# A change to a kernel

A Trainium2 kernel in raw Bass. Each change is traced through the code before it is run; then its result is given, and at the end why.

## The inputs

From the reference program:

~~~python
kernel_name = 'mk_gps_d1_gnn_r8_d510b8'
~~~

The reference program's inputs, by name, type and shape:

~~~text
x: float32 [2500, 512]
src: int32 [42500]
dst: int32 [42500]
edge_type_8: int32 [42500]
L0_gnn_W_self: float32 [512, 512]
L0_gnn_b_self: float32 [512]
L0_gnn_W_rel: float32 [16, 512, 512]
L0_gnn_b_rel: float32 [16, 512]
L0_mix_qkv_w: float32 [1536, 512]
L0_mix_qkv_b: float32 [1536]
L0_mix_out_w: float32 [512, 512]
L0_mix_out_b: float32 [512]
L0_mix_ln_gamma: float32 [512]
L0_mix_ln_beta: float32 [512]
L0_ffn_Ins_tk: float32 [1, 16, 512]
L0_ffn_gate_w: float32 [512, 8]
L0_ffn_expert_w: float32 [8, 512, 512]
L0_ffn_expert_b: float32 [8, 512]
L0_ffn_gamma_w: float32 [8, 512]
L0_ffn_beta_w: float32 [8, 512, 512]
L0_ffn_rmod_w: float32 [512, 8]
~~~

## The kernel

This version passes the check below. Parts that the changes do not touch are left out, as marked.

~~~python
from contextlib import ExitStack
import concourse.bass as bass
from concourse import mybir
F32 = mybir.dt.float32
F32R = mybir.dt.float32r
I32 = mybir.dt.int32
ALU = mybir.AluOpType
ACT = mybir.ActivationFunctionType
AX = mybir.AxisListType
P = 128
N = 2500
NT = 20
NPAD = NT * P
D = 512
KC = D // P
R = 8
NREL = 2 * R
E = 42500
ECOL = E // P
ETAIL = E - ECOL * P
EC = ECOL + 1
MC = 2 * EC
ST = (MC * P - NT) // (2 * P) + NT
GT = 2 * ST
IT = 44
SPI = ST // IT
SCH = 9
NX = 8
NI = 16
EPS = 1e-5
EPSN = 1e-8
HB = 4
GB = 8
assert SPI * IT == ST and MC % (2 * SCH) == 0
SELF, WQ, WK, WV, WO, WX = 16, 17, 18, 19, 20, 21
def build(nc, x, src, dst, et, w_all, b_all, gam_col, bet_col, insT, gate, rmod, gamw, betw, out,
          h_d, xn_d, z_d, tab_d):
    with ExitStack() as ctx:
        def sb(name, shape, dt=F32):
            return ctx.enter_context(nc.sbuf_tensor(name, shape, dt))
        sems = {}
        def sem(name):
            if name not in sems:
                sems[name] = ctx.enter_context(nc.semaphore(name))
            return sems[name]
# ... lines 46 to 48 left out
        with nc.sbuf_tensor("Wh", [P, 2, KC, D], F32R) as Wh, nc.sbuf_tensor("Wl", [P, 2, KC, D], F32R) as Wl:
            pass
        UM = sb("UM", [P, 16, D])
        G = sb("G", [P, GB, D])
        with nc.sbuf_tensor("sph", [P, 2, D], F32R) as sph, nc.sbuf_tensor("spl", [P, 2, D], F32R) as spl:
            pass
        msg = sb("msg", [P, 4 * D], I32)
        HS = sb("HS", [P, HB, D])
# ... lines 57 to 65 left out
        idxr = sb("idxr", [P, 2, 8], I32)
        scr_i = sb("scr_i", [P, 2, SCH], I32)
        scr_v = sb("scr_v", [P, 2, SCH, 2], I32)
        stn = sb("stn", [P, 5, 6])
        mv = sb("mv", [P, NT, 2])
# ... lines 71 to 97 left out
        psb = [ctx.enter_context(nc.psum_tensor(f"ps{i}", [P, D], F32)) for i in range(8)]
# ... lines 99 to 106 left out
        gf = G[:, :, :].rearrange("p a b -> p (a b)")
        bk, msk, scn, pos, tmp = (gf[:, i * MC:(i + 1) * MC] for i in range(5))
        spf = gf[:, 5 * MC:5 * MC + 2 * ST]
        eI = UM[:, 12:14, :].rearrange("p a b -> p (a b)").bitcast(I32)[:, 0:3 * EC].rearrange("p (a b) -> p a b", a=3)
        pay = msg[:, 0:2 * MC].rearrange("p (t c) -> p t c", c=2)
        adr = msg[:, 2 * MC:3 * MC]
        loc = tbl[:, :, :].bitcast(F32)
        def xt(T, k, i):
            return T[:, k * NPAD + i * P:k * NPAD + (i + 1) * P]
        def xt3(T, i):
            return T[:, :].rearrange("p (k n) -> p k n", k=KC)[:, :, i * P:(i + 1) * P]
        def mw(T, q, k):
            return T[:, (q * KC + k) * D:(q * KC + k + 1) * D]
        def mx(T, s, k):
            o = 4 * KC * D + s * D + k * P
            return T[:, o:o + P]
        def mxs(T, s):
            o = 4 * KC * D + s * D
            return T[:, o:o + D]
        def rc(i):
            return rt[:, 8 + i % 2, :]
        def at(i):
            return acc[:, i * D:(i + 1) * D]
        S = sem
        CE = HB
        wsrc = w_all.rearrange("m (k p) n -> (m k) p n", p=P)
        class Chain:
            def __init__(self, eng, name):
                self.eng, self.sem, self.n, self.base = eng, sem(name), 0, 0
            def __call__(self, ins):
                ins.then_inc(self.sem, 1)
                self.n += 1
                self.eng.wait_ge(self.sem, self.base + self.n)
            def enter(self, i, per):
                self.n0, self.per, self.keep = self.n, per, self.base
                self.base = self.base + i * per
            def leave(self, steps):
                assert self.n - self.n0 == self.per, (self.n - self.n0, self.per)
                self.base = self.keep
                self.n = self.n0 + steps * self.per
        def load_w(sp, q, k):
            sp.wait_ge(S("w_lo"), 4 * q + k + 1)
            row = wsrc[4 * q + k] if isinstance(q, int) else wsrc[bass.ds(4 * q + k, 1)].rearrange("a p n -> (a p) n")
            sp.dma_start(Wraw[:, k % 2, :], row).then_inc(S(f"w_raw{k % 2}"), 16)
        def hi_w(act, q, k, dst):
            act.wait_ge(S(f"w_raw{k % 2}"), 16 * (2 * q + k // 2 + 1))
            act.activation(dst, Wraw[:, k % 2, :], ACT.Copy).then_inc(S("w_hi"), 1)
        def lo_w(dve, q, k, dst, hi):
            dve.wait_ge(S("w_hi"), 4 * q + k + 1)
            dve.tensor_tensor(dst, Wraw[:, k % 2, :], hi.bitcast(F32), ALU.subtract).then_inc(S("w_lo"), 1)
        block = ctx.enter_context(nc.Block())
        @block.sync
        def _(sp):
# ... lines 160 to 182 left out
            for g in range(4):
                sp.wait_ge(S("xn_ok"), g + 1)
                sp.dma_start(xn_d[5 * g * P:(5 * g + 5) * P, :].rearrange("(i p) d -> p i d", p=P),
                             acc[:, 5 * g * D:(5 * g + 5) * D].rearrange("p (i d) -> p i d", d=D)).then_inc(S("xn_out"), 16)
            def h_matrix(m, par):
                for k in range(2):
                    load_w(sp, m + 1, k)
                sp.wait_ge(S("h_ev"), CE + 20 * m)
                sp.dma_start(brd[:, 1 - par, :], b_all[bass.ds(m + 1, 1), :].to_broadcast([P, D])).then_inc(S(f"b_in{1 - par}"), 16)
                for i in range(NT):
                    sp.wait_ge(S("h_ev"), CE + 20 * m + i + 1)
                    sp.dma_start(h_d[bass.ds((m * NT + i) * P, P), :], HS[:, i % HB, :]).then_inc(S(f"h_out{i % HB}"), 16)
                    if i in (6, 12):
                        load_w(sp, m + 1, 2 + (i == 12))
            with sp.Fori(0, NREL // 2) as j:
                h_matrix(2 * j, 0)
                h_matrix(2 * j + 1, 1)
            for h in range(2):
                sp.wait_ge(S(f"sc{h}"), 16 * SCH * (MC // SCH // 2))
            sp.dma_start(tbl[:, :, :].rearrange("p t c -> p (t c)"), tab_d.rearrange("(p t) c -> p (t c)", p=P)).then_inc(S("t_in"), 16)
            for q in range(4):
                for k in range(KC):
                    load_w(sp, WQ + q, k)
            sp.wait_ge(S("h_ev"), CE + 20 * (NREL + 1))
            for j, m in enumerate((WK, WV)):
                sp.dma_start(brd[:, j, :], b_all[m:m + 1, :].to_broadcast([P, D])).then_inc(S("mb_in"), 16)
            sp.wait_ge(S("xn_out"), 64)
            with sp.Fori(0, NT) as i:
                sp.wait_ge(S("m_tr"), i)
                sp.dma_start(zb, xn_d[bass.ds(i * P, P), :]).then_inc(S("z_in"), 16)
            sp.dma_start(eb[0:NX, :], b_all[WX:WX + NX, :]).then_inc(S("eb_in"), 16)
            with sp.Fori(0, NX * KC // 2) as c:
                for h in range(2):
                    sp.wait_ge(S("bw_used"), 2 * c + h + 1)
                    sp.dma_start(bw[:, h, :], betw[bass.ds((2 * c + h) * P, P), :]).then_inc(S(f"bw_in{h}"), 16)
            sp.wait_ge(S("m_v"), NT)
            for j, m in enumerate((WQ, WO)):
                sp.dma_start(brd[:, j, :], b_all[m:m + 1, :].to_broadcast([P, D])).then_inc(S("mb_in"), 16)
            with sp.Fori(0, NT - 1) as i:
                sp.wait_ge(S("m_y"), i)
                sp.dma_start(zb, xn_d[bass.ds(i * P, P), :]).then_inc(S("z_in"), 16)
                sp.dma_start(xb, x[bass.ds(i * P, P), :]).then_inc(S("xb_in"), 16)
                sp.wait_ge(S("m_y"), i + 1)
                sp.dma_start(z_d[bass.ds(i * P, P), :], kt).then_inc(S("z_out"), 16)
            i = NT - 1
            sp.wait_ge(S("m_y"), i)
            sp.dma_start(zb, xn_d[i * P:NPAD, :]).then_inc(S("z_in"), 16)
            sp.dma_start(xb[0:N - i * P, :], x[i * P:N, :]).then_inc(S("xb_in"), 16)
            sp.wait_ge(S("m_y"), i + 1)
            sp.dma_start(z_d[i * P:NPAD, :], kt).then_inc(S("z_out"), 16)
            sp.wait_ge(S("z_out"), 16 * NT)
            for k in range(2):
                load_w(sp, WX, k)
            for i in range(HB):
                sp.dma_start(HS[:, i % HB, :], z_d[i * P:(i + 1) * P, :]).then_inc(S(f"f_in{i % HB}"), 16)
            for k in range(2, KC):
                load_w(sp, WX, k)
            for k in range(2):
                load_w(sp, WX + 1, k)
            for i in range(HB, NT):
                sp.wait_ge(S("f_x1"), i - HB + 1)
                sp.dma_start(HS[:, i % HB, :], z_d[i * P:(i + 1) * P, :]).then_inc(S(f"f_in{i % HB}"), 16)
                if i in (11, 16):
                    load_w(sp, WX + 1, 2 + (i == 16))
            with sp.Fori(0, NX - 2) as e:
                for k in range(KC):
                    load_w(sp, WX + 2 + e, k)
# ... lines 250 to 255 left out
        def _(pool):
            ch = Chain(pool, "pool_ch")
            def waited():
                pool.sem_inc(S("pool_waited"), 1)
            pool.memset(eI[:, 0:2, ECOL:EC], NPAD - 1).then_inc(S("e_dummy"), 2)
            pool.memset(eI[:, 2:3, ECOL:EC], 0).then_inc(S("e_dummy"), 1)
# ... lines 262 to 282 left out
            ch(pool.memset(tri8[:], 1.0))
            pool.affine_select(out=tri8[:], in_=tri8[:], compare_op=ALU.is_gt, fill=0.0, base=0,
                               pattern=[[1, NX], [-1, NX]], channel_multiplier=0)
            ch(pool.memset(id8[:], 0.0))
            pool.affine_select(out=id8[:], in_=id8[:], compare_op=ALU.not_equal, fill=1.0, base=0,
                               pattern=[[1, NX], [-1, NX]], channel_multiplier=0).then_inc(S("k_tri"), 1)
            for g in range(4):
                pool.wait_ge(S("ve"), g + 1)
                pool.tensor_tensor(rs[:, 5 * g:5 * g + 5], ve[:, 5 * g:5 * g + 5], mhalf[:, 0:5], ALU.pow).then_inc(S("rs"), 1)
            pool.wait_ge(S("adr"), 1)
            pool.wait_ge(S("t_init"), 16)
            with pool.Fori(0, MC // SCH // 2) as j:
                ch.enter(j, 2)
                for h in range(2):
                    c = (2 * j + h) * SCH
                    pool.wait_ge(S(f"sc{h}"), 16 * SCH * j)
                    waited()
                    pool.tensor_copy(scr_i[:, h, :], adr[:, bass.ds(c, SCH)])
                    ch(pool.tensor_copy(scr_v[:, h, :, :], pay[:, bass.ds(c, SCH), :]))
                    waited()
                    for u in range(SCH):
                        pool.indirect_dma_start(
                            out=tab_d, out_offset=bass.IndirectOffsetOnAxis(ap=scr_i[:, h, u:u + 1], axis=0),
                            in_=scr_v[:, h, u, :], in_offset=None).then_inc(S(f"sc{h}"), 16)
                ch.leave(MC // SCH // 2)
            pool.wait_ge(S("ve2"), 1)
            pool.tensor_tensor(rs2[:], ve2[:], mhalf[:], ALU.pow).then_inc(S("rs2"), 1)
            pool.wait_ge(S("t_in"), 16)
            for h in range(HB):
                pool.wait_ge(S(f"h_out{h}"), 16 * NREL * NT // HB)
            with pool.Fori(0, IT) as it:
                ch.enter(it, 2)
                for h in range(2):
                    for u in range(GB):
                        pool.wait_ge(S(f"g_in{u}"), 16 * (2 * it + h))
                    waited()
                    ch(pool.tensor_copy(idxr[:, h, :], tbl[:, bass.ds(16 * it + 8 * h, 8), 0]))
                    for u in range(GB):
                        s = 4 * h + u // 2
                        pool.wait_ge(S("st_pe" if u % 2 else "st_lo"), SPI * it + s + 1)
                        waited()
                        pool.indirect_dma_start(
                            out=G[:, u, :], out_offset=None, in_=h_d,
                            in_offset=bass.IndirectOffsetOnAxis(ap=idxr[:, h, u:u + 1], axis=0)).then_inc(S(f"g_in{u}"), 16)
                ch.leave(IT)
            for i in range(NT):
                pool.wait_ge(S("f_ve"), i + 1)
                pool.tensor_tensor(rs[:, i:i + 1], ve[:, i:i + 1], mhalf[:, 0:1], ALU.pow).then_inc(S("f_rs"), 1)
        @block.scalar
        def _(act):
            ch = Chain(act, "act_ch")
            def w_half(q, par, ks=range(KC)):
                for k in ks:
                    hi_w(act, q, k, Wh[:, par, k, :])
            for i in range(NT):
                act.wait_ge(S("t_pe"), i + 1)
                act.activation(xt3(xTh, i), psb[4 + i % 2][:].rearrange("p (k c) -> p k c", k=KC), ACT.Copy).then_inc(S("t_hi"), 1)
                if i in (4, 8, 12, 16):
                    w_half(0, 0, [i // 4 - 1])
            with act.Fori(0, NREL // 2) as j:
                for par in range(2):
                    act.wait_ge(S("h_pe"), NT * (2 * j + par))
                    w_half(2 * j + par + 1, 1 - par)
            act.wait_ge(S("h_pe"), NT * (NREL + 1))
            for q in range(4):
                for k in range(KC):
                    hi_w(act, WQ + q, k, mw(xTh, q, k))
            def st_step(it, s):
                st = SPI * it + s
                act.wait_ge(S(f"g_in{2 * (s % 4)}"), 16 * (2 * it + s // 4 + 1))
                act.wait_ge(S("st_pe"), st + 3)
                act.activation(sph[:, s % 2, :], G[:, 2 * (s % 4), :], ACT.Copy).then_inc(S("st_hi"), 1)
            def xm_part(i, used):
                act.wait_ge(S("m_tr"), i + 1)
                act.wait_ge(S("m_lo"), i)
                for k in range(KC):
                    xa = act.activation(xmf[:, k * P:(k + 1) * P], psb[4][:, k * P:(k + 1) * P], ACT.Identity,
                                        bias=bcol[:, k:k + 1], scale=gcol[:, k:k + 1])
                ch(xa)
                act.wait_ge(S(used), i)
                act.activation(mxs(xTh, 0), xmf, ACT.Copy).then_inc(S("m_hi"), 1)
            def elu_part(i):
                act.wait_ge(S("m_k2"), i + 1)
                b = vbias[:, bass.ds(i, 1)]
                act.activation(kE, kt, ACT.Exp, bias=b)
                act.activation(kR, kt, ACT.Relu, bias=b).then_inc(S("m_e"), 1)
            act.wait_ge(S("c_in"), 96)
            act.wait_ge(S("k_tri"), 1)
            with act.Fori(0, NT) as it:
                ch.enter(it, 1)
                for s in range(SPI):
                    if s == 2:
                        xm_part(it, "m_p1")
                    if s == 7:
                        elu_part(it)
                    st_step(it, s)
                ch.leave(NT)
            with act.Fori(0, IT - 2 * NT) as jt:
                for s in range(SPI):
                    st_step(NT + jt, s)
            act.wait_ge(S("m_p1"), NT)
            with act.Fori(0, NT) as jt:
                ch.enter(jt, 1)
                it = IT - NT + jt
                i = NT + jt
                for s in range(SPI):
                    if s == 1:
                        xm_part(i, "m_k")
                    if s == 4:
                        act.wait_ge(S("m_k2"), i + 1)
                        act.activation(kE, kt, ACT.Exp)
                        act.activation(kR, kt, ACT.Relu).then_inc(S("m_e"), 1)
                    if s == 5:
                        act.wait_ge(S("q_tr"), jt + 1)
                        act.activation(zz, psb[4][:], ACT.Copy).then_inc(S("q_t"), 1)
                    if s == 7:
                        act.wait_ge(S("o_f"), jt + 1)
                        act.activation(mxs(xTh, 1), xmf, ACT.Copy).then_inc(S("o_hi"), 1)
                    st_step(it, s)
                ch.leave(NT)
            act.wait_ge(S("z_out"), 16 * NT)
            act.wait_ge(S("m_y"), NT)
            act.wait_ge(S("bb_ok"), 1)
            w_half(WX, 0)
            for i in range(NT):
                act.wait_ge(S("f_tr"), i + 1)
                act.activation(xt3(xTh, i), psb[4 + i % 2][:].rearrange("p (k c) -> p k c", k=KC), ACT.Copy).then_inc(S("f_hi"), 1)
                act.wait_ge(S("f_lg"), i + 1)
                act.activation(rt[:, 2, :], rt[:, 0, :], ACT.Exp, bias=rt[:, 1, 0:1], accum_out=rt[:, 1, 1:2]).then_inc(S("f_ex"), 1)
                if i % 5 == 4:
                    w_half(WX + 1, 1, [i // 5])
            for e in range(2, NX):
                act.wait_ge(S("x_pe"), NT * (e - 1))
                w_half(WX + e, e % 2)
        @block.tensor
        def _(pe):
            def three(ps, lh, ll, rh, rl, first=True, last=True):
                for k in range(KC):
                    a = pe.matmul(ps, lh(k), rh(k), start=(first and k == 0), stop=False)
                    a = pe.matmul(ps, lh(k), rl(k), start=False, stop=False)
                    a = pe.matmul(ps, ll(k), rh(k), start=False, stop=(last and k == KC - 1))
                return a
# ... lines 425 to 437 left out
            pe.wait_ge(S("t_lo"), NT)
            def h_matrix(m, par):
                pe.wait_ge(S("w_lo"), 2 + 4 * (m + 1))
                for i in range(NT):
                    pe.wait_ge(S("h_ev"), 20 * m + i + 1)
                    three(psb[i % HB][:], lambda k: xt(xTh, k, i), lambda k: xt(xTl, k, i),
                          lambda k: Wh[:, par, k, :], lambda k: Wl[:, par, k, :]).then_inc(S("h_pe"), 1)
            with pe.Fori(0, NREL // 2) as j:
                h_matrix(2 * j, 0)
                h_matrix(2 * j + 1, 1)
            h_matrix(NREL, 0)
            def st_step(it, s):
                st = SPI * it + s
                pe.wait_ge(S("st_ev"), st + 1)
                pe.wait_ge(S("st_lo"), 4 + st + 1)
                ps = psb[s % 2][:]
                pe.matmul(ps, ohr[:, s % 2, :], sph[:, s % 2, :], start=True, stop=False)
                pe.matmul(ps, ohr[:, s % 2, :], spl[:, s % 2, :], start=False, stop=False)
                u = 2 * (s % 4) + 1
                pe.wait_ge(S(f"g_in{u}"), 16 * (2 * it + s // 4 + 1))
                pe.matmul(ps, ohf[:, s % 2, :], G[:, u, :], start=False, stop=True).then_inc(S("st_pe"), 1)
            def xm_tr(i):
                pe.wait_ge(S("m_z"), i + 1)
                pe.wait_ge(S("m_hi"), i)
                for k in range(KC):
                    a = pe.transpose(psb[4][:, k * P:(k + 1) * P], zz[:, k * P:(k + 1) * P], ident[:])
                a.then_inc(S("m_tr"), 1)
            def proj(ps, s, q, name):
                three(ps, lambda k: mx(xTh, s, k), lambda k: mx(xTl, s, k),
                      lambda k: mw(xTh, q, k), lambda k: mw(xTl, q, k)).then_inc(S(name), 1)
            pe.wait_ge(S("h_ev"), CE + 20 * (NREL + 1))
            pe.wait_ge(S("zeros"), 1)
            for b in (5, 6):
                pe.matmul(psb[b][:], ltri[:], UM[:, 15, :], start=True, stop=False, skip_group_check=True)
            with pe.Fori(0, NT) as it:
                for s in range(SPI):
                    if s == 1:
                        xm_tr(it)
                    if s == 5:
                        pe.wait_ge(S("w_lo"), 2 + 4 * WX)
                        pe.wait_ge(S("m_lo"), it + 1)
                        pe.wait_ge(S("m_v"), it)
                        proj(psb[2][:], 0, 1, "m_k")
                        proj(psb[3][:], 0, 2, "m_p1")
                    st_step(it, s)
                pe.wait_ge(S("m_k3"), it + 1)
                for k in range(KC):
                    c = slice(k * P, (k + 1) * P)
                    pe.matmul(psb[5][:, c], kt[:, c], vt[:, c], start=False, stop=False, skip_group_check=True)
                    a = pe.matmul(psb[6][:, c], kt[:, c], ones[:], start=False, stop=False, skip_group_check=True)
                a.then_inc(S("m_kv"), 1)
            pe.wait_ge(S("ib_ok"), 1)
            pe.wait_ge(S("m_v"), NT)
            for k in range(KC):
                pe.matmul(psb[2][:, 0:2 * NX], isb[:, k, :], rmg[:, k, NX:3 * NX], start=(k == 0), stop=(k == KC - 1))
            for k in range(KC):
                a = pe.matmul(psb[3][0:NX, 0:2], rmg[:, k, 2 * NX:3 * NX], isb[:, k, 0:2], start=(k == 0), stop=(k == KC - 1))
            a.then_inc(S("rg_pe"), 1)
            pe.matmul(psb[7][0:NX, :], ltri[:, 0:NX], UM[:, 15, :], start=True, stop=False, skip_group_check=True)
            with pe.Fori(0, IT - 2 * NT) as jt:
                pe.wait_ge(S("ib_e"), jt + 1)
                for s in range(SPI):
                    pe.wait_ge(S(f"bw_in{s % 2}"), 16 * (SPI // 2 * jt + s // 2 + 1))
                    pe.matmul(psb[7][0:NX, :], ibr[:, s, :], bw[:, s % 2, :],
                              start=False, stop=False, skip_group_check=True).then_inc(S("bw_used"), 1)
                    st_step(NT + jt, s)
            pe.wait_ge(S("rg_ok"), 1)
            with pe.Fori(0, NT) as jt:
                it = IT - NT + jt
                i = NT + jt
                for s in range(SPI):
                    if s == 0:
                        xm_tr(i)
                    if s == 3:
                        pe.wait_ge(S("m_lo"), i + 1)
                        pe.wait_ge(S("m_k2"), i)
                        proj(psb[2][:], 0, 0, "m_k")
                    if s == 5:
                        pe.wait_ge(S("m_k3"), i + 1)
                        for k in range(KC):
                            a = pe.transpose(psb[4][:, k * P:(k + 1) * P], kt[:, k * P:(k + 1) * P], ident[:])
                        a.then_inc(S("q_tr"), 1)
                    if s == 6:
                        pe.wait_ge(S("kvs_ok"), 1)
                        pe.wait_ge(S("q_t"), jt + 1)
                        pe.wait_ge(S("o_f"), jt)
                        for k in range(KC):
                            c = slice(k * P, (k + 1) * P)
                            pe.matmul(psb[5][:, c], kvs[:, k, 0:P], zz[:, c], start=(k == 0), stop=(k == KC - 1), skip_group_check=True)
                            a = pe.matmul(psb[6][:, c], kvs[:, k, P:2 * P], zz[:, c], start=(k == 0), stop=(k == KC - 1), skip_group_check=True)
                        a.then_inc(S("o_pe"), 1)
                    st_step(it, s)
                pe.wait_ge(S("o_lo"), jt + 1)
                pe.wait_ge(S("m_y"), jt)
                proj(psb[3][:], 1, 3, "o_p")
            pe.wait_ge(S("m_y"), NT)
            pe.wait_ge(S("st_ev"), 2 + ST)
            pe.wait_ge(S("bb_ok"), 1)
            def expert(e, par, pre=None):
                pe.wait_ge(S("w_lo"), 2 + 4 * (WX + e + 1))
                for i in range(NT):
                    if pre:
                        pre(i)
                    pe.wait_ge(S("x_ev"), NT * e + i + 1)
                    three(psb[i % HB][:], lambda k: xt(xTh, k, i), lambda k: xt(xTl, k, i),
                          lambda k: Wh[:, par, k, :], lambda k: Wl[:, par, k, :]).then_inc(S("x_pe"), 1)
            def tr(i):
                pe.wait_ge(S("f_z"), i + 1)
                if i >= 2:
                    pe.wait_ge(S("f_lo"), i - 1)
                for k in range(KC):
                    a = pe.transpose(psb[4 + i % 2][:, k * P:(k + 1) * P], G[:, i % 2, k * P:(k + 1) * P], ident[:])
                a.then_inc(S("f_tr"), 1)
            def gate_i(i):
                pe.wait_ge(S("f_lo"), i + 1)
                if i >= 1:
                    pe.wait_ge(S("f_lg"), i)
                three(psb[6][:, 0:NX], lambda k: xt(xTh, k, i), lambda k: xt(xTl, k, i),
                      lambda k: gth[:, k, :], lambda k: gtl[:, k, :]).then_inc(S("f_gt"), 1)
            def bias_i(i):
                pe.wait_ge(S("f_c"), i + 1)
                if i >= 1:
                    pe.wait_ge(S("f_b2"), i)
                pe.transpose(psb[7][0:NX, 0:P], rc(i), ident[:]).then_inc(S("f_c1"), 1)
                pe.wait_ge(S("f_ct"), i + 1)
                pe.matmul(psb[7][:], cT[0:NX, 0:P], bb[0:NX, :], start=True, stop=True).then_inc(S("f_b"), 1)
            tr(0)
            def pre(i):
                if i + 1 < NT:
                    tr(i + 1)
                gate_i(i)
                if i >= 1:
                    bias_i(i - 1)
            expert(0, 0, pre)
            bias_i(NT - 1)
            with pe.Fori(0, (NX - 2) // 2) as j:
                expert(2 * j + 1, 1)
                expert(2 * j + 2, 0)
            expert(NX - 1, 1)
        @block.vector
        def _(dve):
            ch = Chain(dve, "dve_ch")
            dve.sem_inc(S("h_ev"), HB)
            dve.sem_inc(S("x_ev"), HB)
            dve.sem_inc(S("w_lo"), 2)
            dve.sem_inc(S("st_ev"), 2)
            dve.sem_inc(S("st_lo"), 4)
            dve.sem_inc(S("bw_used"), 2)
            dve.sem_inc(S("st_pe"), 4)
            dve.wait_ge(S("e_in"), 96)
            T = eI[:, 0:2, :].rearrange("p a b -> p (a b)")
            ti = tmp.bitcast(I32)
            ch(dve.tensor_scalar(ti, T, 7, None, ALU.arith_shift_right))
            ch(dve.tensor_copy(bk, ti))
            dve.tensor_scalar(pay[:, 0:MC, 1], T, P - 1, None, ALU.bitwise_and)
            for b in range(NT):
                dve.tensor_scalar(msk, bk, float(b), None, ALU.is_equal, ALU.add, accum_out=cnt[:, b:b + 1]).then_inc(S("cnt"), 1)
                dve.wait_ge(S("cnt"), b + 1)
            dve.scalar_tensor_tensor(pay[:, 0:EC, 0], eI[:, 2, :], float(NPAD), eI[:, 1, :], ALU.mult, ALU.add)
            ch(dve.tensor_scalar(ti[:, 0:EC], eI[:, 2, :], float(NPAD), float(R * NPAD), ALU.mult, ALU.add))
            dve.tensor_tensor(pay[:, EC:MC, 0], ti[:, 0:EC], eI[:, 0, :], ALU.add)
            ch(dve.memset(pos, 0.0))
            def stats(mvt, g):
                for i in range(5 * g, 5 * g + 5):
                    a = dve.bn_stats(stn[:, i - 5 * g, :], at(i))
                ch(a)
                for i in range(5 * g, 5 * g + 5):
                    a = dve.bn_aggr(mvt[:, i, :], stn[:, i - 5 * g, :])
                ch(a)
            def norm(g):
                dve.wait_ge(S("rs"), g + 1)
                for i in range(5 * g, 5 * g + 5):
                    a = dve.tensor_scalar(at(i), at(i), mv[:, i, 0:1], rs[:, i:i + 1], ALU.subtract, ALU.mult)
                a.then_inc(S("xn_ok"), 1)
# ... lines 612 to 651 left out
                    k = i // 4 - 1
                    lo_w(dve, 0, k, Wl[:, 0, k, :], Wh[:, 0, k, :])
            def h_matrix(j, par, nxt=True, between=None):
                m = 2 * j + par
                dve.wait_ge(S(f"b_in{par}"), 16 * (j + 1))
                for i in range(NT):
                    if between:
                        for _ in range(4):
                            op = next(between, None)
                            if op:
                                op()
                    dve.wait_ge(S("h_pe"), 20 * m + i + 1)
                    if nxt:
                        dve.wait_ge(S(f"h_out{i % HB}"), 16 * (5 * m + i // HB))
                    dst = HS[:, i % HB, :] if nxt else at(i)
                    dve.tensor_tensor(dst, psb[i % HB][:], brd[:, par, :], ALU.add).then_inc(S("h_ev"), 1)
                    if nxt and i % 5 == 3:
                        lo_w(dve, m + 1, i // 5, Wl[:, 1 - par, i // 5, :], Wh[:, 1 - par, i // 5, :])
            dve.wait_ge(S("t_init"), 16)
            ops = sort_ops()
            h_matrix(0, 0, between=ops)
            h_matrix(0, 1, between=ops)
            assert next(ops, None) is None
            with dve.Fori(1, NREL // 2) as mj:
                h_matrix(mj, 0)
                h_matrix(mj, 1)
            dve.wait_ge(S("xn_out"), 64)
            h_matrix(NREL // 2, 0, nxt=False)
            for q in range(4):
                for k in range(KC):
# ... lines 682 to 688 left out
            def st_step(it, s):
                st = SPI * it + s
                dve.wait_ge(S("st_pe"), st + 3)
                dve.tensor_scalar(ohr[:, s % 2, :], iotaf[:], loc[:, bass.ds(2 * st, 1), 1], None, ALU.is_equal)
                dve.tensor_scalar(ohf[:, s % 2, :], iotaf[:], loc[:, bass.ds(2 * st + 1, 1), 1], None, ALU.is_equal)
                dve.wait_ge(S("st_hi"), st + 1)
                dve.tensor_tensor(spl[:, s % 2, :], G[:, 2 * (s % 4), :], sph[:, s % 2, :].bitcast(F32),
                                  ALU.subtract).then_inc(S("st_lo"), 1)
            def st_add(it, s):
                st = SPI * it + s
                col = dve.value_load(stoff[0:1, bass.ds(st, 1)], min_val=0, max_val=(NT - 1) * D)
                dve.wait_ge(S("st_pe"), 4 + st + 1)
                dve.wait_ge(S("st_ev"), 2 + st)
                dve.tensor_tensor(acc[:, bass.ds(col, D)], psb[s % 2][:], acc[:, bass.ds(col, D)], ALU.add).then_inc(S("st_ev"), 1)
            def z_part(i, tile):
                dve.wait_ge(S("z_in"), 16 * (i + 1))
                dve.tensor_scalar(zz, zb, mv2[:, bass.ds(tile, 1), 0], rs2[:, bass.ds(tile, 1)],
                                  ALU.subtract, ALU.mult).then_inc(S("m_z"), 1)
            def xm_lo(i):
                dve.wait_ge(S("m_hi"), i + 1)
                dve.tensor_tensor(mxs(xTl, 0), xmf, mxs(xTh, 0).bitcast(F32), ALU.subtract).then_inc(S("m_lo"), 1)
            def agg(it, hooks):
                for s in range(SPI):
                    if s in hooks:
                        hooks[s]()
                    st_step(it, s)
                    if s:
                        st_add(it, s - 1)
                if "end" in hooks:
                    hooks["end"]()
                st_add(it, SPI - 1)
                if "post" in hooks:
                    hooks["post"]()
            with dve.Fori(0, NT) as it:
                def kv_in():
                    dve.wait_ge(S("m_k"), it + 1)
                    dve.wait_ge(S("m_kv"), it)
                    dve.tensor_tensor(kt, psb[2][:], brd[:, 0, :], ALU.add).then_inc(S("m_k2"), 1)
                    dve.wait_ge(S("m_p1"), it + 1)
                    dve.tensor_tensor(vt, psb[3][:], brd[:, 1, :], ALU.add).then_inc(S("m_v"), 1)
                def kp():
                    dve.wait_ge(S("m_e"), it + 1)
                    dve.scalar_tensor_tensor(kt, kE, 1.0, kR, ALU.min, ALU.add).then_inc(S("m_k3"), 1)
                agg(it, {0: lambda: z_part(it, it), 4: lambda: xm_lo(it), 6: kv_in, "end": kp})
            dve.wait_ge(S("m_kv"), NT)
            ch(dve.memset(kvs[:, :, :], 0.0))
            for h in range(2):
                r = slice(64 * h, 64 * h + 64)
                for half, b in ((0, 5), (1, 6)):
                    a = dve.tensor_copy(kvs[r, :, half * P + 64 * h:half * P + 64 * h + 64],
                                        psb[b][r, :].rearrange("p (k c) -> p k c", k=KC)[:, :, 64 * h:64 * h + 64])
            a.then_inc(S("kvs_ok"), 1)
            ch(dve.tensor_reduce(isum[:], ins_s[:], AX.X, ALU.add))
            ch(dve.tensor_scalar(isum[:], isum[:], 1.0 / NI, None, ALU.mult))
            for k in range(KC):
                a = dve.tensor_scalar(isb[:, k, :], ones[:], isum[:, k:k + 1], None, ALU.mult)
# ... lines 745 to 749 left out
            dve.tensor_copy(g8[:], psb[3][0:NX, 0:2]).then_inc(S("rg_ok"), 1)
            with dve.Fori(0, IT - 2 * NT) as jt:
                dve.wait_ge(S("bw_used"), 2 + SPI * jt)
                for s in range(SPI):
                    a = dve.tensor_scalar(ibr[:, s, :], id8[:, bass.ds(2 * jt + s // KC, 1), :].rearrange("p a e -> p (a e)"),
                                          isum[:, s % KC:s % KC + 1], None, ALU.mult)
                a.then_inc(S("ib_e"), 1)
                agg(NT + jt, {})
            dve.wait_ge(S("mb_in"), 64)
            with dve.Fori(0, NT) as jt:
                ch.enter(jt, 4)
                i = NT + jt
                def q_in():
                    dve.wait_ge(S("m_k"), i + 1)
                    dve.wait_ge(S("z_out"), 16 * jt)
                    dve.tensor_tensor(kt, psb[2][:], brd[:, 0, :], ALU.add).then_inc(S("m_k2"), 1)
                def qp():
                    dve.wait_ge(S("m_e"), i + 1)
                    dve.scalar_tensor_tensor(kt, kE, 1.0, kR, ALU.min, ALU.add).then_inc(S("m_k3"), 1)
                def o_f():
                    dve.wait_ge(S("o_pe"), jt + 1)
                    ch(dve.tensor_scalar(kR, psb[6][:], EPSN, None, ALU.add))
                    ch(dve.reciprocal(kR, kR))
                    dve.tensor_tensor(xmf, psb[5][:], kR, ALU.mult).then_inc(S("o_f"), 1)
                def o_lo():
                    dve.wait_ge(S("o_hi"), jt + 1)
                    dve.tensor_tensor(mxs(xTl, 1), xmf, mxs(xTh, 1).bitcast(F32), ALU.subtract).then_inc(S("o_lo"), 1)
                def y():
                    dve.wait_ge(S("o_p"), jt + 1)
                    ch(dve.tensor_tensor(kt, psb[3][:], brd[:, 1, :], ALU.add))
                    ch(dve.tensor_tensor(kt, kt, zb, ALU.add))
                    dve.wait_ge(S("xb_in"), 16 * (jt + 1))
                    dve.tensor_tensor(kt, kt, xb, ALU.add).then_inc(S("m_y"), 1)
                agg(IT - NT + jt, {0: lambda: z_part(i, jt), 2: lambda: xm_lo(i), 4: q_in, 5: qp, 7: o_f,
                                   "end": o_lo, "post": y})
                ch.leave(NT)
            dve.wait_ge(S("eb_in"), 16)
            dve.wait_ge(S("bw_used"), 2 + NX * KC)
            dve.scalar_tensor_tensor(bb[0:NX, :], eb[0:NX, :], g8[:, 0:1], psb[7][0:NX, :], ALU.mult, ALU.add).then_inc(S("bb_ok"), 1)
            def lo_x(e, k):
                lo_w(dve, WX + e, k, Wl[:, e % 2 if isinstance(e, int) else pr, k, :],
                     Wh[:, e % 2 if isinstance(e, int) else pr, k, :])
            for k in range(KC):
                lo_x(0, k)
            def x_part(i):
                dve.wait_ge(S(f"f_in{i % HB}"), 16 * (i // HB + 1))
                a = dve.scalar_tensor_tensor(at(i), at(i), 0.0, HS[:, i % HB, :], ALU.max, ALU.add)
                a.then_inc(S("f_x1"), 1)
                dve.wait_ge(S("f_x1"), i + 1)
                ch(dve.bn_stats(stn[:, 0, :], at(i)))
                ch(dve.bn_aggr(mv[:, i, :], stn[:, 0, :]))
                dve.tensor_scalar(ve[:, i:i + 1], mv[:, i, 1:2], EPS, None, ALU.add).then_inc(S("f_ve"), 1)
            def n_part(i):
                dve.wait_ge(S("f_rs"), i + 1)
                dve.tensor_scalar(G[:, i % 2, :], at(i), mv[:, i, 0:1], rs[:, i:i + 1], ALU.subtract, ALU.mult).then_inc(S("f_z"), 1)
            def t_lo(i):
                dve.wait_ge(S("f_hi"), i + 1)
                dve.tensor_tensor(xt3(xTl, i), psb[4 + i % 2][:].rearrange("p (k c) -> p k c", k=KC),
                                  xt3(xTh, i).bitcast(F32), ALU.subtract).then_inc(S("f_lo"), 1)
# ... lines 809 to 825 left out
            def bias_add(i):
                dve.wait_ge(S("f_c1"), i + 1)
                dve.tensor_copy(cT[0:NX, 0:P], psb[7][0:NX, 0:P]).then_inc(S("f_ct"), 1)
                dve.wait_ge(S("f_b"), i + 1)
                dve.tensor_tensor(at(i), at(i), psb[7][:], ALU.add).then_inc(S("f_b2"), 1)
            def x_add(e, i):
                dve.wait_ge(S("x_pe"), NT * e + i + 1)
                c = e * NT + i
                dve.scalar_tensor_tensor(at(i), psb[i % HB][:], cgm[:, bass.ds(c, 1)], at(i), ALU.mult, ALU.add).then_inc(S("x_ev"), 1)
# ... lines 835 to 851 left out
            x_add(0, NT - 1)
            def expert(e, par, nxt=True):
                dve.wait_ge(S("x_ev"), HB + NT * e)
                for i in range(NT):
                    x_add(e, i)
                    if nxt and i % 5 == 3:
                        k = i // 5
                        lo_w(dve, WX + e + 1, k, Wl[:, 1 - par, k, :], Wh[:, 1 - par, k, :])
            with dve.Fori(0, (NX - 2) // 2) as j:
                expert(2 * j + 1, 1)
                expert(2 * j + 2, 0)
            expert(NX - 1, 1, nxt=False)
def kernel(x, src, dst, edge_type_8, L0_gnn_W_self, L0_gnn_b_self, L0_gnn_W_rel, L0_gnn_b_rel, L0_mix_qkv_w,
           L0_mix_qkv_b, L0_mix_out_w, L0_mix_out_b, L0_mix_ln_gamma, L0_mix_ln_beta, L0_ffn_Ins_tk, L0_ffn_gate_w,
           L0_ffn_expert_w, L0_ffn_expert_b, L0_ffn_gamma_w, L0_ffn_beta_w, L0_ffn_rmod_w):
    import numpy as np
    import concourse.bacc as bacc
    from concourse.bass_utils import run_bass_kernel_spmd as run
    A = np.asarray
    w_all = np.concatenate([
# ... lines 872 to 875 left out
    def by_k(a):
        return A(a).reshape(KC, P, -1).transpose(1, 0, 2)
# ... lines 878 to 886 left out
    aps = [nc.dram_tensor(f"in_{k}", v.shape, mybir.dt.from_np(v.dtype), kind="ExternalInput").ap() for k, v in ins.items()]
    out = nc.dram_tensor("out_0", (N, D), F32, kind="ExternalOutput").ap()
    h_d = nc.dram_tensor("h_scratch", (NREL * NPAD, D), F32, kind="Internal").ap()
    xn_d = nc.dram_tensor("xn_scratch", (NPAD, D), F32, kind="Internal").ap()
    z_d = nc.dram_tensor("z_scratch", (NPAD, D), F32, kind="Internal").ap()
    tab_d = nc.dram_tensor("table_scratch", (GT * P, 2), I32, kind="Internal").ap()
# ... lines 893 to 896 left out
~~~

## The check

Each version is built for the chip and then run in the instruction-level simulator with its race detector on. The run must end, and the outputs must be finite and agree with the reference within bounds. A version can fail by a data race, a semaphore race, a deadlock, NaN or inf, wrong values, a read of memory that it has not written, or a refusal by the build. The simulator fills memory that was never written with NaN and refuses most reads of bytes that still belong to an earlier tile.

## Change 1, to the kernel above

~~~diff
--- before.py
+++ after.py
@@ -129,6 +129,7 @@
             return acc[:, i * D:(i + 1) * D]
         S = sem
         CE = HB
+        C1, C16 = 1, 16
         wsrc = w_all.rearrange("m (k p) n -> (m k) p n", p=P)
         class Chain:
             def __init__(self, eng, name):
@@ -208,29 +209,29 @@
                 sp.dma_start(brd[:, j, :], b_all[m:m + 1, :].to_broadcast([P, D])).then_inc(S("mb_in"), 16)
             sp.wait_ge(S("xn_out"), 64)
             with sp.Fori(0, NT) as i:
-                sp.wait_ge(S("m_tr"), i)
+                sp.wait_ge(S("m_tr"), C1 + i)
                 sp.dma_start(zb, xn_d[bass.ds(i * P, P), :]).then_inc(S("z_in"), 16)
             sp.dma_start(eb[0:NX, :], b_all[WX:WX + NX, :]).then_inc(S("eb_in"), 16)
             with sp.Fori(0, NX * KC // 2) as c:
                 for h in range(2):
                     sp.wait_ge(S("bw_used"), 2 * c + h + 1)
                     sp.dma_start(bw[:, h, :], betw[bass.ds((2 * c + h) * P, P), :]).then_inc(S(f"bw_in{h}"), 16)
-            sp.wait_ge(S("m_v"), NT)
+            sp.wait_ge(S("m_v"), C1 + NT)
             for j, m in enumerate((WQ, WO)):
                 sp.dma_start(brd[:, j, :], b_all[m:m + 1, :].to_broadcast([P, D])).then_inc(S("mb_in"), 16)
             with sp.Fori(0, NT - 1) as i:
-                sp.wait_ge(S("m_y"), i)
+                sp.wait_ge(S("m_y"), C1 + i)
                 sp.dma_start(zb, xn_d[bass.ds(i * P, P), :]).then_inc(S("z_in"), 16)
                 sp.dma_start(xb, x[bass.ds(i * P, P), :]).then_inc(S("xb_in"), 16)
-                sp.wait_ge(S("m_y"), i + 1)
+                sp.wait_ge(S("m_y"), C1 + i + 1)
                 sp.dma_start(z_d[bass.ds(i * P, P), :], kt).then_inc(S("z_out"), 16)
             i = NT - 1
-            sp.wait_ge(S("m_y"), i)
+            sp.wait_ge(S("m_y"), C1 + i)
             sp.dma_start(zb, xn_d[i * P:NPAD, :]).then_inc(S("z_in"), 16)
             sp.dma_start(xb[0:N - i * P, :], x[i * P:N, :]).then_inc(S("xb_in"), 16)
-            sp.wait_ge(S("m_y"), i + 1)
+            sp.wait_ge(S("m_y"), C1 + i + 1)
             sp.dma_start(z_d[i * P:NPAD, :], kt).then_inc(S("z_out"), 16)
-            sp.wait_ge(S("z_out"), 16 * NT)
+            sp.wait_ge(S("z_out"), C16 + 16 * NT)
             for k in range(2):
                 load_w(sp, WX, k)
             for i in range(HB):
@@ -291,20 +292,25 @@
                 pool.tensor_tensor(rs[:, 5 * g:5 * g + 5], ve[:, 5 * g:5 * g + 5], mhalf[:, 0:5], ALU.pow).then_inc(S("rs"), 1)
             pool.wait_ge(S("adr"), 1)
             pool.wait_ge(S("t_init"), 16)
-            with pool.Fori(0, MC // SCH // 2) as j:
-                ch.enter(j, 2)
+            def scatter(j):
                 for h in range(2):
                     c = (2 * j + h) * SCH
-                    pool.wait_ge(S(f"sc{h}"), 16 * SCH * j)
-                    waited()
+                    if not isinstance(j, int):
+                        pool.wait_ge(S(f"sc{h}"), 16 * SCH * j)
+                        waited()
                     pool.tensor_copy(scr_i[:, h, :], adr[:, bass.ds(c, SCH)])
                     ch(pool.tensor_copy(scr_v[:, h, :, :], pay[:, bass.ds(c, SCH), :]))
-                    waited()
+                    if not isinstance(j, int):
+                        waited()
                     for u in range(SCH):
                         pool.indirect_dma_start(
                             out=tab_d, out_offset=bass.IndirectOffsetOnAxis(ap=scr_i[:, h, u:u + 1], axis=0),
                             in_=scr_v[:, h, u, :], in_offset=None).then_inc(S(f"sc{h}"), 16)
-                ch.leave(MC // SCH // 2)
+            scatter(0)
+            with pool.Fori(1, MC // SCH // 2) as j:
+                ch.enter(j - 1, 2)
+                scatter(j)
+                ch.leave(MC // SCH // 2 - 1)
             pool.wait_ge(S("ve2"), 1)
             pool.tensor_tensor(rs2[:], ve2[:], mhalf[:], ALU.pow).then_inc(S("rs2"), 1)
             pool.wait_ge(S("t_in"), 16)
@@ -313,9 +319,6 @@
             with pool.Fori(0, IT) as it:
                 ch.enter(it, 2)
                 for h in range(2):
-                    for u in range(GB):
-                        pool.wait_ge(S(f"g_in{u}"), 16 * (2 * it + h))
-                    waited()
                     ch(pool.tensor_copy(idxr[:, h, :], tbl[:, bass.ds(16 * it + 8 * h, 8), 0]))
                     for u in range(GB):
                         s = 4 * h + u // 2
@@ -341,25 +344,25 @@
                     w_half(0, 0, [i // 4 - 1])
             with act.Fori(0, NREL // 2) as j:
                 for par in range(2):
-                    act.wait_ge(S("h_pe"), NT * (2 * j + par))
+                    act.wait_ge(S("h_pe"), C1 + NT * (2 * j + par))
                     w_half(2 * j + par + 1, 1 - par)
-            act.wait_ge(S("h_pe"), NT * (NREL + 1))
+            act.wait_ge(S("h_pe"), C1 + NT * (NREL + 1))
             for q in range(4):
                 for k in range(KC):
                     hi_w(act, WQ + q, k, mw(xTh, q, k))
             def st_step(it, s):
                 st = SPI * it + s
-                act.wait_ge(S(f"g_in{2 * (s % 4)}"), 16 * (2 * it + s // 4 + 1))
+                act.wait_ge(S(f"g_in{2 * (s % 4)}"), C16 + 16 * (2 * it + s // 4 + 1))
                 act.wait_ge(S("st_pe"), st + 3)
                 act.activation(sph[:, s % 2, :], G[:, 2 * (s % 4), :], ACT.Copy).then_inc(S("st_hi"), 1)
             def xm_part(i, used):
-                act.wait_ge(S("m_tr"), i + 1)
-                act.wait_ge(S("m_lo"), i)
+                act.wait_ge(S("m_tr"), C1 + i + 1)
+                act.wait_ge(S("m_lo"), C1 + i)
                 for k in range(KC):
                     xa = act.activation(xmf[:, k * P:(k + 1) * P], psb[4][:, k * P:(k + 1) * P], ACT.Identity,
                                         bias=bcol[:, k:k + 1], scale=gcol[:, k:k + 1])
                 ch(xa)
-                act.wait_ge(S(used), i)
+                act.wait_ge(S(used), C1 + i)
                 act.activation(mxs(xTh, 0), xmf, ACT.Copy).then_inc(S("m_hi"), 1)
             def elu_part(i):
                 act.wait_ge(S("m_k2"), i + 1)
@@ -380,7 +383,7 @@
             with act.Fori(0, IT - 2 * NT) as jt:
                 for s in range(SPI):
                     st_step(NT + jt, s)
-            act.wait_ge(S("m_p1"), NT)
+            act.wait_ge(S("m_p1"), C1 + NT)
             with act.Fori(0, NT) as jt:
                 ch.enter(jt, 1)
                 it = IT - NT + jt
@@ -396,12 +399,12 @@
                         act.wait_ge(S("q_tr"), jt + 1)
                         act.activation(zz, psb[4][:], ACT.Copy).then_inc(S("q_t"), 1)
                     if s == 7:
-                        act.wait_ge(S("o_f"), jt + 1)
+                        act.wait_ge(S("o_f"), C1 + jt + 1)
                         act.activation(mxs(xTh, 1), xmf, ACT.Copy).then_inc(S("o_hi"), 1)
                     st_step(it, s)
                 ch.leave(NT)
-            act.wait_ge(S("z_out"), 16 * NT)
-            act.wait_ge(S("m_y"), NT)
+            act.wait_ge(S("z_out"), C16 + 16 * NT)
+            act.wait_ge(S("m_y"), C1 + NT)
             act.wait_ge(S("bb_ok"), 1)
             w_half(WX, 0)
             for i in range(NT):
@@ -458,7 +461,7 @@
                 pe.matmul(ps, ohf[:, s % 2, :], G[:, u, :], start=False, stop=True).then_inc(S("st_pe"), 1)
             def xm_tr(i):
                 pe.wait_ge(S("m_z"), i + 1)
-                pe.wait_ge(S("m_hi"), i)
+                pe.wait_ge(S("m_hi"), C1 + i)
                 for k in range(KC):
                     a = pe.transpose(psb[4][:, k * P:(k + 1) * P], zz[:, k * P:(k + 1) * P], ident[:])
                 a.then_inc(S("m_tr"), 1)
@@ -475,8 +478,8 @@
                         xm_tr(it)
                     if s == 5:
                         pe.wait_ge(S("w_lo"), 2 + 4 * WX)
-                        pe.wait_ge(S("m_lo"), it + 1)
-                        pe.wait_ge(S("m_v"), it)
+                        pe.wait_ge(S("m_lo"), C1 + it + 1)
+                        pe.wait_ge(S("m_v"), C1 + it)
                         proj(psb[2][:], 0, 1, "m_k")
                         proj(psb[3][:], 0, 2, "m_p1")
                     st_step(it, s)
@@ -487,7 +490,7 @@
                     a = pe.matmul(psb[6][:, c], kt[:, c], ones[:], start=False, stop=False, skip_group_check=True)
                 a.then_inc(S("m_kv"), 1)
             pe.wait_ge(S("ib_ok"), 1)
-            pe.wait_ge(S("m_v"), NT)
+            pe.wait_ge(S("m_v"), C1 + NT)
             for k in range(KC):
                 pe.matmul(psb[2][:, 0:2 * NX], isb[:, k, :], rmg[:, k, NX:3 * NX], start=(k == 0), stop=(k == KC - 1))
             for k in range(KC):
@@ -509,7 +512,7 @@
                     if s == 0:
                         xm_tr(i)
                     if s == 3:
-                        pe.wait_ge(S("m_lo"), i + 1)
+                        pe.wait_ge(S("m_lo"), C1 + i + 1)
                         pe.wait_ge(S("m_k2"), i)
                         proj(psb[2][:], 0, 0, "m_k")
                     if s == 5:
@@ -520,7 +523,7 @@
                     if s == 6:
                         pe.wait_ge(S("kvs_ok"), 1)
                         pe.wait_ge(S("q_t"), jt + 1)
-                        pe.wait_ge(S("o_f"), jt)
+                        pe.wait_ge(S("o_f"), C1 + jt)
                         for k in range(KC):
                             c = slice(k * P, (k + 1) * P)
                             pe.matmul(psb[5][:, c], kvs[:, k, 0:P], zz[:, c], start=(k == 0), stop=(k == KC - 1), skip_group_check=True)
@@ -528,9 +531,9 @@
                         a.then_inc(S("o_pe"), 1)
                     st_step(it, s)
                 pe.wait_ge(S("o_lo"), jt + 1)
-                pe.wait_ge(S("m_y"), jt)
+                pe.wait_ge(S("m_y"), C1 + jt)
                 proj(psb[3][:], 1, 3, "o_p")
-            pe.wait_ge(S("m_y"), NT)
+            pe.wait_ge(S("m_y"), C1 + NT)
             pe.wait_ge(S("st_ev"), 2 + ST)
             pe.wait_ge(S("bb_ok"), 1)
             def expert(e, par, pre=None):
@@ -579,6 +582,9 @@
             ch = Chain(dve, "dve_ch")
             dve.sem_inc(S("h_ev"), HB)
             dve.sem_inc(S("x_ev"), HB)
+            for name in ("m_tr", "m_y", "h_pe", "m_lo", "m_p1", "m_k", "m_hi", "m_v", "o_f", "m_kv"):
+                dve.sem_inc(S(name), C1)
+            dve.sem_inc(S("z_out"), C16)
             dve.sem_inc(S("w_lo"), 2)
             dve.sem_inc(S("st_ev"), 2)
             dve.sem_inc(S("st_lo"), 4)
@@ -660,7 +666,7 @@
                             op = next(between, None)
                             if op:
                                 op()
-                    dve.wait_ge(S("h_pe"), 20 * m + i + 1)
+                    dve.wait_ge(S("h_pe"), C1 + 20 * m + i + 1)
                     if nxt:
                         dve.wait_ge(S(f"h_out{i % HB}"), 16 * (5 * m + i // HB))
                     dst = HS[:, i % HB, :] if nxt else at(i)
@@ -705,7 +711,7 @@
                 dve.tensor_scalar(zz, zb, mv2[:, bass.ds(tile, 1), 0], rs2[:, bass.ds(tile, 1)],
                                   ALU.subtract, ALU.mult).then_inc(S("m_z"), 1)
             def xm_lo(i):
-                dve.wait_ge(S("m_hi"), i + 1)
+                dve.wait_ge(S("m_hi"), C1 + i + 1)
                 dve.tensor_tensor(mxs(xTl, 0), xmf, mxs(xTh, 0).bitcast(F32), ALU.subtract).then_inc(S("m_lo"), 1)
             def agg(it, hooks):
                 for s in range(SPI):
@@ -721,16 +727,16 @@
                     hooks["post"]()
             with dve.Fori(0, NT) as it:
                 def kv_in():
-                    dve.wait_ge(S("m_k"), it + 1)
-                    dve.wait_ge(S("m_kv"), it)
+                    dve.wait_ge(S("m_k"), C1 + it + 1)
+                    dve.wait_ge(S("m_kv"), C1 + it)
                     dve.tensor_tensor(kt, psb[2][:], brd[:, 0, :], ALU.add).then_inc(S("m_k2"), 1)
-                    dve.wait_ge(S("m_p1"), it + 1)
+                    dve.wait_ge(S("m_p1"), C1 + it + 1)
                     dve.tensor_tensor(vt, psb[3][:], brd[:, 1, :], ALU.add).then_inc(S("m_v"), 1)
                 def kp():
                     dve.wait_ge(S("m_e"), it + 1)
                     dve.scalar_tensor_tensor(kt, kE, 1.0, kR, ALU.min, ALU.add).then_inc(S("m_k3"), 1)
                 agg(it, {0: lambda: z_part(it, it), 4: lambda: xm_lo(it), 6: kv_in, "end": kp})
-            dve.wait_ge(S("m_kv"), NT)
+            dve.wait_ge(S("m_kv"), C1 + NT)
             ch(dve.memset(kvs[:, :, :], 0.0))
             for h in range(2):
                 r = slice(64 * h, 64 * h + 64)
@@ -760,8 +766,8 @@
                 ch.enter(jt, 4)
                 i = NT + jt
                 def q_in():
-                    dve.wait_ge(S("m_k"), i + 1)
-                    dve.wait_ge(S("z_out"), 16 * jt)
+                    dve.wait_ge(S("m_k"), C1 + i + 1)
+                    dve.wait_ge(S("z_out"), C16 + 16 * jt)
                     dve.tensor_tensor(kt, psb[2][:], brd[:, 0, :], ALU.add).then_inc(S("m_k2"), 1)
                 def qp():
                     dve.wait_ge(S("m_e"), i + 1)
~~~

### Trace

1. Hunks in order.
   - Constants `C1, C16 = 1, 16` are added.
   - Sync: `C1` is added to the waits on m_tr, m_v and m_y, and `C16` to z_out. These guard zb, xb, kt and brd.
   - Pool scatter: trip 0 is peeled as `scatter(0)`. Its sc0/sc1 waits and `waited()` calls go. It touches scr_i, scr_v and tab_d.
   - Pool gather: the eight g_in waits and one `waited()` before the idxr copy are removed. It touches idxr and G.
   - Scalar: `C1` on h_pe, m_tr, m_lo, used (m_p1 or m_k), o_f and m_y; `C16` on z_out and on the even g_in semaphores in `st_step`.
   - Tensor: `C1` on m_hi, m_lo, m_v, o_f and m_y.
   - Vector: ten semaphores are raised by `C1` at the start and z_out by `C16`; waits on h_pe, m_hi, m_k, m_kv, m_p1 and z_out are raised to match.

2. Constants. ECOL = 42500 // 128 = 332, EC = 333, MC = 666. ST = (85248 - 20) // 256 + 20 = 332 + 20 = 352. SPI = 352 / 44 = 8. Scatter trips: 666 // 9 // 2 = 37.

3. Seeds against shifted waits. The seed list is `("m_tr", "m_y", "h_pe", "m_lo", "m_p1", "m_k", "m_hi", "m_v", "o_f", "m_kv")` plus z_out.
   - m_tr: sync waits 1 + i, Activation 1 + i + 1. First trip: 1 is met by the seed; 2 needs the first transpose.
   - m_y: sync waits 1, then 2; Tensor 1 + jt; the final waits are 21 = 1 + 20. These match.
   - h_pe: Activation waits 1 + 20·(2j + par); Vector 1 + 20m + i + 1. The last Activation wait is 1 + 340, and 17 matrices give 340. Matches.
   - m_lo, m_hi, m_v, m_k, m_p1, o_f, m_kv: each printed wait on them is shifted by one, including `used` through `xm_part`. `o_f` is waited for by Activation at 1 + jt + 1 and by Tensor at 1 + jt.
   - z_out: 16 + 320 at the end and 16 + 16·jt in `q_in`. Matches.
   - Shifted but not in the list: `S(f"g_in{2 * (s % 4)}")`, that is g_in0, g_in2, g_in4 and g_in6. Nothing printed seeds them. This one is followed in step 6.

4. Can a seed race with a real increment, so that a wait is met by either? For h_pe, Tensor's first `then_inc(S("h_pe"), 1)` follows `pe.wait_ge(S("t_lo"), NT)`. The count of t_lo comes from the transposed-input work on Vector, whose producing lines are left out, so that order is not fully printed. For m_tr, Tensor waits for m_z, which Vector raises in `z_part`, far after the seed in its own stream. m_hi, m_lo, m_k and the rest descend from m_tr. z_out follows m_y, which Vector raises. No competing increment shows in the printed lines.

5. Peeled scatter. For j = 0, h = 0 and 1, the columns are c = 0 and 9. The removed waits were for sc ≥ 0, already met at zero. `scatter(0)` makes two `ch` calls, so n goes to 2, and each ends in a wait for 1 and 2. Then `ch.enter(j - 1, 2)` at j = 1 gives base 0 and waits 3, 4; at j = 36, base 70 gives 73 and 74, and total calls are 37·2 = 74. `leave(36)` sets n to 2 + 72 = 74. At j = 1 the sc wait is 144 = 9·16, which is all of trip 0 on that half. So scr_i and scr_v are not overwritten early. The removed `waited()` only raises pool_waited; no printed wait reads that name.

6. The even g_in wait at trip it = 0, s = 0. Activation runs `act.wait_ge(S(f"g_in{2 * (s % 4)}"), C16 + 16 * (2 * it + s // 4 + 1))`: g_in0 ≥ 16 + 16·1 = 32. Who raises g_in0? Only the Pool gather with u = 0, by 16 each.
   - First gather: h = 0, u = 0, s = 0, with `S("st_lo")` ≥ 1. The seed `dve.sem_inc(S("st_lo"), 4)` satisfies it. g_in0 reaches 16.
   - Second gather on g_in0: h = 1, u = 0, s = 4·1 + 0 = 4, so st_lo ≥ 5 is required. The seed supplies only 4. The fifth must come from Vector's `st_step(0, 0)`.
   - That Vector line is preceded by `dve.wait_ge(S("st_hi"), st + 1)`, st_hi ≥ 1.
   - st_hi is raised only by Activation's copy into `sph`, directly behind the wait for g_in0 ≥ 32.
   So Activation waits on Pool's second gather, Pool on Vector's st_lo, and Vector on Activation's st_hi.

7. Could another route give the fifth st_lo or the extra 16? st_lo is otherwise raised only by the seed. st_hi has no seed in the printed lines. Tensor's `st_step` waits st_lo ≥ 4 + 0 + 1 = 5 and is stuck too. Could a left-out line already raise g_in0 by 16? The diff adds no such line, and before the change Activation waited for 16 at s = 0 to mean the first gather had landed. With a pre-existing seed that wait would have passed before any gather. The old Pool wait `16 * (2 * it + h)`, 16 at h = 1, also counts from zero. The odd semaphores on Tensor still count from zero, 16 at step 1. The even ones therefore start at zero, and the cycle stands.

8. Remaining place: the idxr rewrite without the g_in waits. At it = 1, h = 0, the readers of idxr[:, 0, :] are gathers of it = 0, h = 0. Before that, Pool at h = 1 required st_lo ≥ 8 (step 3 subtracted, behind g_in6) and st_pe ≥ 8 (step 3 matmul, behind g_in7). Each u of the first half is covered by its own st_lo or st_pe wait, which follows a full 16 on that gather's semaphore. The Trainium skill's DMA page says only the full increment means the data has landed, and the original unshifted consumer waits asked for exactly that. The removal closes on those waits.

9. Does the run reach step 6 without an earlier fault? The h matrices, scatter, table load and h_out waits match as counted. At the start of aggregation Activation first waits c_in and k_tri, unchanged, then s = 0 of it = 0.

10. Weighing: the unseeded `C16` on even g_in forms a cycle that no schedule avoids, at the very first aggregation step. The peel, the idxr removal and the ten `C1` shifts close. The forecast is a run that stops with Activation, Pool, Vector and Tensor all waiting.

Verdict before the run: it deadlocks (chance of passing: 3 in 100).

### Result

The version deadlocked.

~~~text
DeadlockException: Deadlock detected!
simulate(): machine quiescent with 10 timeline(s) still parked — deadlock:
  Core 0: ACT waits for PL, PL waits for DVE, DVE waits for ACT.
  The program has branches, so an instruction said to be still to come may never run.
  Core 0: ACT is stuck at I-8539 (FusedRegOps, just before kernel.py:357): g_in0 (Sem155) is 16 and must be >= 32. PL I-1109 (DMACopy, kernel.py:327) adds 16 on each pass of its loop, and PL is stuck in that loop at I-1166; 1 more instruction would add to it.
  Core 0: PL is stuck at I-1166 (EventSemaphore, just before kernel.py:327): st_lo (Sem154) is 4 and must be >= 5. DVE I-5915 (TensorTensor, kernel.py:701) would add 1, but DVE is stuck at it; 23 more instructions would add to it.
  Core 0: DVE is stuck at I-5915 (TensorTensor, kernel.py:701): st_hi (Sem171) is 0 and must be >= 1. ACT I-1416 (Activation, kernel.py:357) would add 1, but comes 1 instruction after I-8539, where ACT is stuck; 23 more instructions would add to it.
  Core 0: PE is stuck at I-2803 (Matmult, kernel.py:457): st_lo (Sem154) is 4 and must be >= 5. DVE I-5915 (TensorTensor, kernel.py:701) would add 1, but DVE is stuck at it; 23 more instructions would add to it.
  Core 0: SP is stuck at I-8511 (FusedRegOps, just before kernel.py:213): m_tr (Sem126) is 1 and must b
~~~

## Trying a fix

Step 6 found it: Activation needs `g_in0` at 32 with 16 present, Pool needs `st_lo` 5 with 4, Vector needs `st_hi` 1 with 0. The unseeded `C16` must go; that one line covers g_in0, g_in2, g_in4 and g_in6, and other printed shifts have seeds.

~~~diff
--- before.py
+++ after.py
@@ -353,5 +353,5 @@
             def st_step(it, s):
                 st = SPI * it + s
-                act.wait_ge(S(f"g_in{2 * (s % 4)}"), C16 + 16 * (2 * it + s // 4 + 1))
+                act.wait_ge(S(f"g_in{2 * (s % 4)}"), 16 * (2 * it + s // 4 + 1))
                 act.wait_ge(S("st_pe"), st + 3)
                 act.activation(sph[:, s % 2, :], G[:, 2 * (s % 4), :], ACT.Copy).then_inc(S("st_hi"), 1)
~~~

The first copy into `sph` now waits for 16, which the first gather supplies, so `st_hi`, `st_lo` and the second gather can follow. Each later gather on an even slot waits for the `st_lo` of the step that used that slot, so the removed Pool waits stay covered. The shifts on m_tr, m_y, o_f and z_out run for the first time past this point; they balance in the printed lines, and only a left-out waiter remains a small risk. Chance of passing: 91 in 100.

The patched version passed the check.

The run confirms that the cycle is gone and that the remaining shifts, the peel and the thinner gather waits passed together, though none was tested alone, and the patched version was not run on a chip. The patch cures the fault and gives up only the shift on the even g_in semaphores. One correction: m_tr's shift did not "run for the first time past this point", since Sync had already passed `C1 + i` at i = 0 on the seed.

## Why change 1 failed

A shifted wait keeps its meaning only if its semaphore is also raised by the same amount, by an increment that does not depend on that wait. Without that, the wait here asks for one gather more, and it hangs if that gather depends on the waiting engine or never comes. The rule comes from the code's own counts. Before the change the wait counted from zero and asked for exactly the gather whose data it copies. A chip, not run, would hang too: the Trainium skill's page on debugging hangs lists an unsatisfiable set of semaphore waits as a cause.

The trace in hindsight. The forecast was right, and step 6 decided it. Step 3 holds: every printed wait on the ten listed semaphores is shifted by one. Step 5 is off in its absolute counts, such as "n goes to 2" and the waits 3, 4, 73 and 74: the same Pool chain has already counted `ch(pool.memset(tri8[:], 1.0))` and `ch(pool.memset(id8[:], 0.0))`, so n is at least 2 before `scatter(0)` and each of those values is higher by that start. Its conclusion stands, because `enter` and `leave` count relative to n, and 37 trips of two calls add 74. Step 4 is too cautious in calling the order for h_pe not fully printed: before its first `h_pe` increment Tensor also runs `pe.wait_ge(S("w_lo"), 2 + 4 * (m + 1))`, which asks for 6, and every printed raise of w_lo is on Vector behind the new seeds. For the other seeds it rested on the wait chains from m_z and m_y, which Vector raises behind the seeds; step 7 argued around left-out lines that no seed for g_in0 exists, and the message settles that. The pass of the patched version answers the doubts about the peeled scatter, the removed g_in waits and the seeds for the simulator only.

To carry over. When a change offsets waits on a list of semaphores and seeds them to match, pair every shifted wait with its seed, including names built from an index such as `g_in{2 * (s % 4)}`, and follow an unseeded one to whether the extra increment depends on the waiting engine or never comes.
